# A change to a kernel

A Trainium2 kernel in Tile for eight cores. Each change is traced through the code before it is run; then its result is given, and at the end why.

## The inputs

From the reference program:

~~~python
kernel_name = 'mk_adaln_attn_ffn_d1_seqx_r4_a5fdd5'
~~~

The reference program's inputs, by name, type and shape, before any split over the cores:

~~~text
x: bfloat16 [8, 256, 512]
cond_2048: bfloat16 [8, 512]
L0_cond_b: bfloat16 [512]
L0_attn_qkv_w: bfloat16 [1536, 512]
L0_attn_qkv_b: bfloat16 [1536]
L0_attn_out_w: bfloat16 [512, 512]
L0_attn_out_b: bfloat16 [512]
L0_attn_alibi_slopes: bfloat16 [16]
L0_cond2_Wq: bfloat16 [256, 256]
L0_cond2_Wk: bfloat16 [256, 256]
L0_cond2_Wv: bfloat16 [256, 256]
L0_cond2_b: bfloat16 [1]
L0_ffn_gate_cp: bfloat16 [8134]
L0_ffn_up_cp: bfloat16 [8134]
L0_ffn_down_cp: bfloat16 [8134]
~~~

## The kernel

This version passes the check below.

~~~python
import numpy as np
import ml_dtypes
import concourse.bass as bass
import concourse.tile as tile
from concourse import mybir
BF = mybir.dt.bfloat16
F32 = mybir.dt.float32
I32 = mybir.dt.int32
AF = mybir.ActivationFunctionType
OP = mybir.AluOpType
AX = mybir.AxisListType
NPB = ml_dtypes.bfloat16
NCTRL = 8134
NSAMP = 2048 * 512
PADL = 16
NEG = -1.0e9
NEG2 = -1.0e30
WG = 12
WD = 24
RD = 256
ET = mybir.EngineType
ENG = (ET.PE, ET.Activation, ET.DVE)
LIM = 80.0
def input_shard_spec():
    return {"x": (("core_a", "core_b", "hbm"), None, None)}
def _spline_tables():
    t = np.linspace(0.0, NCTRL - 1.0, NSAMP, dtype=np.float64)
    i = np.clip(np.floor(t).astype(np.int64), 0, NCTRL - 2)
    f = (t - i).astype(np.float32).astype(np.float64)
    w = 0.5 * np.stack(
        [-f + 2 * f**2 - f**3, 2 - 5 * f**2 + 3 * f**3, f + 4 * f**2 - 3 * f**3, -(f**2) + f**3], 0
    )
    idx = np.stack([np.clip(i + k, 0, NCTRL - 1) for k in (-1, 0, 1, 2)], 0)
    def family(L, rank, wbase, W):
        R = NSAMP // L
        A = np.zeros((R, L, W))
        rows = np.repeat(np.arange(R), L)
        cols = np.tile(np.arange(L), R)
        for k in range(4):
            c = idx[k] - wbase[rows]
            assert c.min() >= 0 and c.max() < W, (c.min(), c.max())
            np.add.at(A, (rows, cols, c), w[k])
        M = A.transpose(1, 0, 2).reshape(L, R * W)
        _, vec = np.linalg.eigh(M @ M.T)
        B = vec[:, ::-1][:, :rank]
        G = np.einsum("lk,rlw->rwk", B, A)
        return B, G
    r8 = (np.arange(8) * 4067) // 4
    rows = np.arange(2048)
    core, q = rows // 256, rows % 256
    wb = r8[core] + 127 * (q // 32) + 4 * (q % 32) - 3
    B, G = family(512, 128, wb, WG)
    rows = np.arange(512)
    core, q = rows // 64, rows % 64
    wbd = r8[core] + 254 * (q // 16) + 16 * (q % 16) - 4
    Bd, Gd = family(2048, RD, wbd, WD)
    Bt = B.reshape(4, 128, 128).transpose(1, 0, 2)
    Gt = G.reshape(8, 2, 128, WG, 128).transpose(0, 2, 1, 3, 4)
    Bdt = Bd.reshape(16, 128, RD).transpose(1, 0, 2)
    Gdt = Gd.reshape(8, 64, WD, RD)
    return [np.ascontiguousarray(a).astype(NPB) for a in (Bt, Gt, Bdt, Gdt)]
def kernel(tc, ins, outs):
    nc = tc.nc
    out = outs[0]
    pe, dve, act, pool, sp = nc.tensor, nc.vector, nc.scalar, nc.gpsimd, nc.sync
    PS = bass.MemoryType.PSUM
    Bt, Gt, Bdt, Gdt = _spline_tables()
    B_c = nc.inline_tensor(Bt, name="splB")
    G_c = nc.inline_tensor(Gt, name="splG")
    Bd_c = nc.inline_tensor(Bdt, name="splBd")
    Gd_c = nc.inline_tensor(Gdt, name="splGd")
    ident_c = nc.inline_tensor(np.eye(128).astype(NPB), name="identc")
    cst = np.zeros((128, 1028))
    ms = np.where(np.arange(128)[None, :] > np.arange(128)[:, None], NEG, 0.0)
    cst[:, 0:128] = ms
    cst[:, 128:256] = ms.T
    cst[0::32, 256:512] = 1
    cst[1::32, 256:512] = np.arange(256)
    cst[0, 512:640] = 1
    cst[0, 768:1024] = -np.arange(256)
    cst[1, 768:1024] = 1
    cst[:, 1024:1028] = np.kron(np.eye(4), np.ones((32, 1)))
    cst[0, 640 + 17 : 768 : 32] = 1
    cst_c = nc.inline_tensor(cst.astype(NPB), name="cstc")
    zero_c = nc.inline_tensor(np.zeros((3, PADL)).astype(NPB), name="zeroc")
    kq = np.zeros((128, 2), np.float32)
    kq[16::32, 0] = -1.0
    kq[17::32, 1] = 1.0
    kq_c = nc.inline_tensor(kq, name="kqc")
    pid = nc.partition_id()
    cnt = [0]
    def nm(s):
        cnt[0] += 1
        return f"{s}{cnt[0]}"
    def mm(o, l, r, st, sp_, **k):
        pe.matmul(o, l, r, start=st, stop=sp_, **k)
    with (
        tc.tile_pool(name="const", bufs=1) as cp,
        tc.tile_pool(name="work", bufs=1) as wp,
        tc.tile_pool(name="ppool", bufs=5) as pp,
        tc.tile_pool(name="p2pool", bufs=2) as p2,
        tc.tile_pool(name="dram", bufs=1, space=bass.MemoryType.DRAM) as dp,
    ):
        ident = cp.tile([128, 128], BF, name="ident")
        vecs = wp.tile([32, 128], BF, name="vecs")
        vecb = wp.tile([12, 128], BF, name="vecb")
        x_sb = wp.tile([128, 2, 512], BF, name="x_sb")
        w_sb = [wp.tile([128, 4, 512], BF, name=f"w_sb{a}") for a in range(4)]
        sl_sb = wp.tile([1, 16], BF, name="sl_sb")
        lsl = wp.tile([128, 4, 128], BF, name="lsl")
        vb_sb = wp.tile([128, 512], BF, name="vb_sb")
        cst_sb = cp.tile([128, 1028], BF, name="cst_sb")
        maskS, maskT, ek = cst_sb[:, 0:128], cst_sb[:, 128:256], cst_sb[:, 256:512]
        e0, e17 = cst_sb[:, 512:640], cst_sb[:, 640:768]
        prow, e4 = cst_sb[:, 768:1024], cst_sb[:, 1024:1028]
        kq_sb = cp.tile([128, 2], F32, name="kq_sb")
        mrow = wp.tile([128, 512], BF, name="mrow")
        b2_sb = wp.tile([1, 1], BF, name="b2_sb")
        obt = wp.tile([128, 512], BF, name="obt")
        brow = wp.tile([128, 512], BF, name="brow")
        w2 = wp.tile([128, 3, 2, 256], BF, name="w2")
        g_sb = wp.tile([128, 2, WG, 128], BF, name="g_sb")
        gd_sb = wp.tile([64, WD, RD], BF, name="gd_sb")
        b_sb = cp.tile([128, 4, 128], BF, name="b_sb")
        bd_sb = cp.tile([128, 16, RD], BF, name="bd_sb")
        win = wp.tile([128, 2, 2, WG], BF, name="win")
        wind = wp.tile([64, WD], BF, name="wind")
        xT = [wp.tile([128, 263], BF, name=f"xT{d}") for d in range(4)]
        nmx = [wp.tile([128, 2, 4, 32], BF, name=f"nmx{g}") for g in range(4)]
        w2T = wp.tile([128, 2, 2, 16, 32], BF, name="w2T")
        wvT = wp.tile([128, 2, 256], BF, name="wvT")
        v2 = [wp.tile([128, 16, 32], BF, name=f"v2{t}") for t in range(4)]
        vN = [wp.tile([128, 16, 33], BF, name=f"vN{t}") for t in range(2)]
        cond = ins["cond_2048"]
        wv = ins["L0_attn_qkv_w"][:, :].rearrange("(a p) d -> p a d", p=128)
        LP = NCTRL + 2 * PADL
        cpd = dp.tile([3, LP], BF, name="cpd")
        sp.dma_start(out=ident[:], in_=ident_c[:, :])
        act.dma_start(out=vecs[0:32, :], in_=cond[:, :].rearrange("k (a p) -> (k a) p", p=128))
        act.dma_start(out=vecb[0:4, :], in_=ins["L0_cond_b"][:].rearrange("(a p) -> a p", p=128))
        act.dma_start(out=vecb[4:12, :], in_=ins["L0_attn_qkv_b"][0:1024].rearrange("(a p) -> a p", p=128))
        sp.dma_start(out=x_sb[:], in_=ins["x"][0].rearrange("(a p) d -> p a d", p=128))
        for a in range(2):
            sp.dma_start(out=w_sb[a][:], in_=wv[:, 4 * a : 4 * a + 4, :])
        sp.dma_start(out=cst_sb[:], in_=cst_c[:, :])
        sp.dma_start(out=w_sb[2][:], in_=wv[:, 8:12, :])
        sp.dma_start(
            out=vb_sb[:], in_=ins["L0_attn_qkv_b"][1024:1536].rearrange("(o d) -> o d", o=1).to_broadcast([128, 512])
        )
        for n, k in enumerate(("L0_cond2_Wq", "L0_cond2_Wk", "L0_cond2_Wv")):
            sp.dma_start(out=w2[:, n], in_=ins[k][:, :].rearrange("(a p) d -> p a d", p=128))
        sp.dma_start(out=w_sb[3][:], in_=ins["L0_attn_out_w"][:, :].rearrange("(a p) d -> p a d", p=128))
        sp.dma_start(out=kq_sb[:], in_=kq_c[:, :])
        sp.dma_start(out=b2_sb[:], in_=ins["L0_cond2_b"][:].rearrange("(o d) -> o d", o=1))
        for n, k in enumerate(("L0_ffn_gate_cp", "L0_ffn_up_cp", "L0_ffn_down_cp")):
            pool.dma_start(out=cpd[n : n + 1, PADL : PADL + NCTRL], in_=ins[k][:].rearrange("(o d) -> o d", o=1))
        for o in (0, PADL + NCTRL):
            pool.dma_start(out=cpd[:, o : o + PADL], in_=zero_c[:, :])
        pool.dma_start(out=mrow[:], in_=cond[bass.ds(pid, 1), :].to_broadcast([128, 512]))
        boff = (pid * 4067) // 4
        def window(n, off, dims):
            a = cpd[n : n + 1, bass.ds(boff + off, 1)]
            return bass.AP(a.tensor, a.offset, dims)
        sched = tc.manual_schedule(engines={ET.PE, ET.Activation, ET.DVE, ET.Pool, ET.SP})
        vt = wp.tile([128, 32], F32, name="vt")
        vb = wp.tile([128, 12], F32, name="vb")
        qbs = wp.tile([128, 4], F32, name="qbs")
        cT = [wp.tile([128, 256], BF, name=f"cT{d}") for d in range(4)]
        diag = [wp.tile([128, 8, 128], BF, name=f"diag{d}") for d in range(4)]
        wT = [wp.tile([128, 4, 512], BF, name=f"wT{g}") for g in range(4)]
        qkT = wp.tile([128, 2, 4, 256], BF, name="qkT")
        mqk = wp.tile([128, 8], F32, name="mqk")
        mpr = wp.tile([128, 4], BF, name="mpr")
        nsl = wp.tile([1, 16], F32, name="nsl")
        bnd = wp.tile([1, 16], F32, name="bnd")
        bmx = wp.tile([1, 1], F32, name="bmx")
        flagA = wp.tile([1, 1], I32, name="flagA")
        flagB = wp.tile([1, 1], I32, name="flagB")
        R_sb = wp.tile([128, 4, 256], BF, name="R_sb")
        oT = [wp.tile([128, 256], BF, name=f"oT{g}") for g in range(4)]
        x2b = [wp.tile([128, 512], BF, name=f"x2b{t}") for t in range(2)]
        x2f = [wp.tile([128, 512], F32, name=f"x2f{t}") for t in range(2)]
        q2 = [wp.tile([128, 512], BF, name=f"q2{g}") for g in range(4)]
        k2 = [wp.tile([128, 512], BF, name=f"k2{g}") for g in range(4)]
        kbt = wp.tile([128, 512], BF, name="kbt")
        qbt = [wp.tile([128, 512], BF, name=f"qbt{g}") for g in range(4)]
        nmx2 = wp.tile([128, 4, 4, 32], BF, name="nmx2")
        y_sb = [wp.tile([128, 4, 64], BF, name=f"y_sb{g}") for g in range(4)]
        mine = wp.tile([128, 640], BF, name="mine")
        every = wp.tile([128, 8, 640], BF, name="every")
        mmax = wp.tile([128, 1], F32, name="mmax")
        m1 = wp.tile([128, 1], F32, name="m1")
        cmx = wp.tile([1, 1], F32, name="cmx")
        bb = wp.tile([1, 1], F32, name="bb")
        crow = wp.tile([1, 512], F32, name="crow")
        dg = [wp.tile([128, WG, 2, 128], BF, name=f"dg{t}") for t in range(2)]
        dd_ = wp.tile([64, WD, 64], BF, name="dd_")
        sc = float(1.0 / np.sqrt(32.0))
        with (
            sched,
            tc.tile_pool(name="psA", bufs=2, space=PS) as psA,
            tc.tile_pool(name="psB", bufs=4, space=PS) as psB,
        ):
            def pair(shape=(128, 2, 512), dtype=F32):
                return psA.tile(list(shape), dtype, tag="pair", name=nm("pair"))
            def acc(shape=(128, 512), dtype=F32):
                return psB.tile(list(shape), dtype, tag="acc", name=nm("acc"))
            for d in range(4):
                dve.memset(xT[d][:, 0:7], 0.0)
            dve.memset(w2T[:], 0.0)
            pool.memset(lsl[:], 0.0)
            pool.memset(obt[:], 0.0)
            pool.memset(brow[:], 0.0)
            for t in range(2):
                pool.memset(vN[t][:, :, 32:33], 1.0)
            slo = ins["L0_attn_alibi_slopes"][:].rearrange("(o g j) -> o g j", o=1, g=4)
            for r in range(2):
                sp.dma_start(out=lsl[r : r + 1, :, r:128:32], in_=slo)
            sp.dma_start(out=sl_sb[:], in_=ins["L0_attn_alibi_slopes"][:].rearrange("(o h) -> o h", o=1))
            sp.dma_start(out=obt[0:1, :], in_=ins["L0_attn_out_b"][:].rearrange("(o d) -> o d", o=1))
            sp.dma_start(out=b_sb[:], in_=B_c[:, :, :])
            sp.dma_start(out=bd_sb[:], in_=Bd_c[:, :, :])
            for n in range(2):
                for t in range(2):
                    pool.dma_start(
                        out=win[:, n, t, :], in_=window(n, PADL - 3 + 508 * t, [[127, 4], [4, 32], [1, WG]])
                    )
            pool.dma_start(out=wind[:], in_=window(2, PADL - 4, [[254, 4], [16, 16], [1, WD]]))
            pool.dma_start(out=g_sb[:], in_=G_c[bass.ds(pid, 1), :, :, :, :].rearrange("o p a w k -> p (o a) w k"))
            pool.dma_start(out=gd_sb[:], in_=Gd_c[bass.ds(pid, 1), :, :, :].rearrange("o p w k -> p (o w) k"))
            for t in range(2):
                for c in range(0, WG, 4):
                    pool.tensor_tensor(
                        out=dg[t][:, c : c + 4],
                        in0=ident[:].unsqueeze(1).unsqueeze(1).to_broadcast([128, 4, 2, 128]),
                        in1=win[:, :, t, c : c + 4].rearrange("p n c -> p c n").unsqueeze(3).to_broadcast([128, 4, 2, 128]),
                        op=OP.mult,
                    )
            for c in range(0, WD, 8):
                pool.tensor_tensor(
                    out=dd_[:, c : c + 8],
                    in0=ident[0:64, 0:64].unsqueeze(1).to_broadcast([64, 8, 64]),
                    in1=wind[:, c : c + 8].unsqueeze(2).to_broadcast([64, 8, 64]),
                    op=OP.mult,
                )
            for t in range(4):
                pool.memset(v2[t][:, :, 16:32], 1.0)
            for g in range(4):
                pool.memset(nmx[g][:], 0.0)
            pool.memset(nmx2[:], 0.0)
            warm = pair((128, 8, 128), F32)
            for w in range(8):
                mm(warm[:, w], ident[:], ident[:], w % 4 == 0, w % 4 == 3, skip_group_check=True)
            psv = acc((128, 32), BF)
            pe.transpose(psv[:], vecs[:], ident[0:32, 0:32])
            dve.tensor_copy(out=vt[:], in_=psv[:])
            def dg1(eng, d, k):
                o, s = diag[d][:, k], vt[:, 4 * k + d : 4 * k + d + 1]
                if eng is act:
                    act.mul(out=o, in_=ident[:], mul=s)
                else:
                    eng.tensor_scalar(out=o, in0=ident[:], scalar1=s, scalar2=None, op0=OP.mult)
            for k in range(8):
                dg1(dve, 0, k)
                dg1(act, 1, k)
            for hf in range(2):
                ps = acc((128, 2, 256), BF)
                for d in range(2):
                    for t in range(2):
                        c0 = (2 * hf + d) * 128
                        pe.transpose(ps[:, d, t * 128 : (t + 1) * 128], x_sb[:, t, c0 : c0 + 128], ident[:])
                for d in range(2):
                    if hf == 0:
                        dve.tensor_copy(out=xT[d][:, 7:263], in_=ps[:, d])
                    else:
                        act.copy(out=xT[2 + d][:, 7:263], in_=ps[:, d])
            psb = acc((128, 12), BF)
            pe.transpose(psb[:], vecb[:], ident[0:12, 0:12])
            for k in range(8):
                dg1(dve, 2, k)
            for k in range(4):
                dg1(dve, 3, k)
                dg1(act, 3, 4 + k)
            dve.tensor_copy(out=vb[:], in_=psb[:])
            def conv(hf):
                ps = acc((128, 2, 256))
                for dd in range(2):
                    d = 2 * hf + dd
                    for k in range(8):
                        mm(ps[:, dd], diag[d][:, k], xT[d][:, k : k + 256], k == 0 and dd == 0, k == 7,
                           skip_group_check=True)
                for dd in range(2):
                    d = 2 * hf + dd
                    dve.tensor_scalar(out=cT[d][:], in0=ps[:, dd], scalar1=vb[:, d : d + 1], scalar2=None, op0=OP.add)
            def wtrans(g, engs):
                for hf in range(2):
                    ps = acc((128, 2, 512), BF)
                    for dd in range(2):
                        d = 2 * hf + dd
                        for o in range(4):
                            pe.transpose(
                                ps[:, dd, o * 128 : (o + 1) * 128], w_sb[g][:, o, d * 128 : (d + 1) * 128], ident[:]
                            )
                    dst = wT[g][:, 2 * hf : 2 * hf + 2]
                    if engs[hf] is act:
                        act.copy(out=dst, in_=ps[:])
                    else:
                        dve.tensor_copy(out=dst, in_=ps[:])
            wtrans(0, (act, act))
            conv(0)
            wtrans(1, (act, dve))
            conv(1)
            ps = pair((128, 4, 256))
            for g in range(4):
                mm(ps[:, g], lsl[:, g], prow, g % 2 == 0, True, skip_group_check=True)
            act.copy(out=R_sb[:], in_=ps[:])
            dve.tensor_scalar(out=qbs[:], in0=vb[:, 4:8], scalar1=sc, scalar2=None, op0=OP.mult)
            def qk(g):
                ps = acc((128, 2, 256))
                for n in range(2):
                    for d in range(4):
                        mm(ps[:, n], wT[n][:, d, g * 128 : (g + 1) * 128], cT[d][:], n == 0 and d == 0, d == 3,
                           skip_group_check=True)
                dve.tensor_scalar(
                    out=qkT[:, 0, g], in0=ps[:, 0], scalar1=sc, scalar2=qbs[:, g : g + 1], op0=OP.mult, op1=OP.add
                )
                act.activation(out=qkT[:, 1, g], in_=ps[:, 1], func=AF.Identity, bias=vb[:, 8 + g : 9 + g])
            def vproj(t):
                ps = acc()
                for d in range(4):
                    mm(ps[:], cT[d][:, t * 128 : (t + 1) * 128], wT[2][:, d], d == 0, d == 3)
                dve.tensor_tensor(
                    out=vN[t][:, :, 0:32], in0=ps[:].rearrange("p (h e) -> p h e", h=16),
                    in1=vb_sb[:].rearrange("p (h e) -> p h e", h=16), op=OP.add,
                )
            def smax(g):
                pr = [pair(), pair()]
                for main in (True, False):
                    for q in range(2):
                        w = 128 * (q + 1)
                        for j in range(4):
                            r = 32 * j
                            o = pr[j // 2][:, j % 2, 128 * q : 128 + 256 * q]
                            if main:
                                mm(o, qkT[r : r + 32, 0, g, q * 128 : (q + 1) * 128], qkT[r : r + 32, 1, g, 0:w], q == 0,
                                   False, skip_group_check=True, tile_position=(r, 0))
                            else:
                                mm(o, R_sb[r : r + 32, g, 128 * q : 128 * q + 128], ek[r : r + 32, 0:w], False, False,
                                   skip_group_check=True, tile_position=(r, 0))
                for p in range(2):
                    for j in range(2):
                        mm(pr[p][:, j, 0:512].rearrange("p (a b) -> p a b", a=2)[:, :, 0:128], ident[:],
                           maskS.unsqueeze(1).to_broadcast([128, 2, 128]), False, True, skip_group_check=True)
                    for q in range(2):
                        dve.tensor_reduce(
                            out=nmx[g][:, q, 2 * p : 2 * p + 2, 0], in_=pr[p][:, :, 128 * q : 128 + 256 * q],
                            axis=AX.X, op=OP.max, negate=True,
                        )
            def rows(g):
                ps = acc((128, 256), BF)
                for q in range(2):
                    pe.transpose(
                        ps[:, q * 128 : (q + 1) * 128], nmx[g][:, q].rearrange("p j e -> p (j e)"), ident[:]
                    )
                dve.tensor_tensor(out=R_sb[:, g], in0=ps[:], in1=R_sb[:, g], op=OP.add)
            def probs(g, into=None):
                pr = [pair(), pair()]
                for main in (True, False):
                    for k in range(2):
                        for j in range(4):
                            r = 32 * j
                            o = pr[j // 2][:, j % 2, 256 * k : 256 + 128 * k]
                            lo = qkT[r : r + 32, 1, g, k * 128 : (k + 1) * 128] if main else ek[r : r + 32, k * 128 : (k + 1) * 128]
                            ro = qkT[r : r + 32, 0, g, 128 * k : 256] if main else R_sb[r : r + 32, g, 128 * k : 256]
                            mm(o, lo, ro, main and k == 0, False, skip_group_check=True, tile_position=(r, 0))
                pts = []
                for p in range(2):
                    for j in range(2):
                        mm(pr[p][:, j, 0:512].rearrange("p (a b) -> p a b", a=2)[:, :, 0:128], ident[:],
                           maskT.unsqueeze(1).to_broadcast([128, 2, 128]), False, True, skip_group_check=True)
                    pT = into[p] if into else pp.tile([128, 2, 384], BF, tag="pT", name=nm("pT"))
                    act.activation(out=pT[:], in_=pr[p][:, :, 0:384], func=AF.Exp)
                    pts.append(pT)
                return pts
            def pvals(g, pts):
                pv = acc((128, 2, 4, 33))
                for j in range(4):
                    pT = pts[j // 2][:, j % 2]
                    for q, k, c in ((0, 0, 0), (1, 0, 128), (1, 1, 256)):
                        mm(pv[:, q, j], pT[:, c : c + 128], vN[k][:, 4 * g + j], j == 0 and c == 0, j == 3 and c == 256,
                           skip_group_check=True)
                rc = p2.tile([128, 2, 4], F32, tag="rc", name=nm("rc"))
                dve.reciprocal(out=rc[:], in_=pv[:, :, :, 32])
                on = p2.tile([128, 2, 4, 32], BF, tag="on", name=nm("on"))
                dve.tensor_tensor(
                    out=on[:], in0=pv[:, :, :, 0:32], in1=rc[:].unsqueeze(3).to_broadcast([128, 2, 4, 32]), op=OP.mult
                )
                return on
            def otrans(g, on):
                ps = acc((128, 256), BF)
                for q in range(2):
                    pe.transpose(ps[:, q * 128 : (q + 1) * 128], on[:, q].rearrange("p h e -> p (h e)"), ident[:])
                dve.tensor_copy(out=oT[g][:], in_=ps[:])
            def w2trans(n):
                ps = acc((128, 2, 256), BF)
                for o in range(2):
                    for c in range(2):
                        pe.transpose(
                            ps[:, c, o * 128 : (o + 1) * 128], w2[:, n, o, c * 128 : (c + 1) * 128], ident[:]
                        )
                if n < 2:
                    for c in range(2):
                        act.copy(out=w2T[:, n, c, :, 0:16], in_=ps[:, c, :].rearrange("p (h e) -> p h e", h=16))
                else:
                    act.copy(out=wvT[:], in_=ps[:])
            def spl_gate(t):
                ps = acc((128, 2, 128))
                for c in range(WG):
                    mm(ps[:].rearrange("p n i -> p (n i)"), g_sb[:, t, c], dg[t][:, c].rearrange("p n i -> p (n i)"),
                       c == 0, c == WG - 1)
                dve.tensor_copy(out=mine[:, 0:512].rearrange("p (n t i) -> p n t i", n=2, t=2)[:, :, t, :], in_=ps[:])
            def spl_down():
                ps = acc((128, 2, 64))
                for c in range(WD):
                    for k in range(2):
                        mm(ps[:, k], gd_sb[:, c, k * 128 : (k + 1) * 128], dd_[:, c], c == 0 and k == 0,
                           c == WD - 1, skip_group_check=True)
                dve.tensor_copy(out=mine[:, 512:640].rearrange("p (k h) -> p k h", k=2), in_=ps[:])
            def maskterms():
                dve.tensor_reduce(out=mmax[:], in_=mrow[:], axis=AX.X, op=OP.max)
                dve.tensor_scalar(out=flagB[:], in0=mmax[0:1, :], scalar1=1.0, scalar2=None, op0=OP.is_equal)
                dve.tensor_scalar(out=m1[:], in0=mmax[:], scalar1=1.0, scalar2=0.25, op0=OP.is_equal, op1=OP.mult)
                for o, i in ((crow, mrow[0:1, :]), (cmx, mmax[0:1, :])):
                    dve.tensor_scalar(out=o[:], in0=i, scalar1=-1.0, scalar2=1.0, op0=OP.mult, op1=OP.add)
                    dve.tensor_scalar(out=o[:], in0=o[:], scalar1=NEG2, scalar2=None, op0=OP.mult)
                dve.scalar_tensor_tensor(
                    out=bb[:], in0=m1[0:1, :], scalar=4.0, in1=b2_sb[:], op0=OP.mult, op1=OP.mult
                )
                dve.tensor_scalar(
                    out=brow[0:1, :], in0=crow[:], scalar1=cmx[:], scalar2=bb[:], op0=OP.subtract, op1=OP.add
                )
            def bound_max():
                dve.tensor_scalar(out=nsl[:], in0=sl_sb[:], scalar1=-255.0, scalar2=0.0, op0=OP.mult, op1=OP.max)
                dve.tensor_reduce(
                    out=mqk[:], in_=qkT[:].rearrange("p n g q -> p (n g) q"), axis=AX.X, op=OP.max,
                    apply_absolute_value=True,
                )
                dve.tensor_tensor(out=mpr[:], in0=mqk[:, 0:4], in1=mqk[:, 4:8], op=OP.mult)
            def bound_flag():
                ps = acc((1, 16))
                for g in range(4):
                    mm(ps[:, 4 * g : 4 * g + 4], mpr[:, g : g + 1], e4, g == 0, g == 3, skip_group_check=True)
                dve.tensor_tensor(out=bnd[:], in0=ps[:], in1=nsl[:], op=OP.add)
                dve.tensor_reduce(out=bmx[:], in_=bnd[:], axis=AX.X, op=OP.max)
                dve.tensor_scalar(out=flagA[:], in0=bmx[:], scalar1=LIM, scalar2=None, op0=OP.is_le)
            for g in range(4):
                qk(g)
            P, O = {}, {}
            P[0] = probs(0)
            bound_max()
            wtrans(2, (dve, act))
            vproj(0)
            vproj(1)
            bound_flag()
            maskterms()
            for n in range(3):
                w2trans(n)
            wtrans(3, (act, dve))
            safeA = nc.values_load(flagA[0:1, 0:1], engines=ENG, min_val=0, max_val=1)
            rowB = nc.values_load(flagB[0:1, 0:1], engines=ENG, min_val=0, max_val=1)
            with tc.If(safeA < 1):
                for g in range(4):
                    smax(g)
                    rows(g)
                probs(0, P[0])
            P[1] = probs(1)
            O[0] = pvals(0, P[0])
            P[2] = probs(2)
            ps = acc()
            mm(ps[:], e17, brow[:], True, True)
            act.activation(out=kbt[:], in_=ps[:], func=AF.Identity, bias=kq_sb[:, 0:1])
            spl_gate(0)
            otrans(0, O[0])
            O[1] = pvals(1, P[1])
            P[3] = probs(3)
            for g in range(4):
                act.activation(out=qbt[g][:], in_=x_sb[:, 0], func=AF.Identity, scale=0.0, bias=kq_sb[:, 1:2])
            spl_gate(1)
            otrans(1, O[1])
            O[2] = pvals(2, P[2])
            O[3] = pvals(3, P[3])
            otrans(2, O[2])
            x2p = [acc(), acc()]
            for t in range(2):
                mm(x2p[t][:], ident[:], x_sb[:, t], True, False)
                mm(x2p[t][:], e0, obt[:], False, False)
            otrans(3, O[3])
            for g in range(4):
                for t in range(2):
                    mm(x2p[t][:], oT[g][:, t * 128 : (t + 1) * 128], wT[3][:, g], False, g == 3)
            dve.tensor_copy(out=x2b[0][:], in_=x2p[0][:])
            act.copy(out=x2b[1][:], in_=x2p[1][:])
            dve.tensor_copy(out=x2f[0][:], in_=x2p[0][:])
            act.copy(out=x2f[1][:], in_=x2p[1][:])
            spl_down()
            with tc.collective(replica_groups=[list(range(8))], shared_outs=[every[:]], sems=1) as cc:
                (recv,) = cc.sems
                inc = cc.remote_dma_broadcast_einops(every[:], mine[:], remote_sem=recv, repeat="R p f -> S p R f")
                cc.wait_inc(recv, inc, acquire=[every[:]])
            def qk2q(g):
                ps = acc()
                for c in range(2):
                    mm(ps[:], w2T[:, 0, c, 4 * g : 4 * g + 4, :].rearrange("p h e -> p (h e)"), x2b[c][:], c == 0, c == 1)
                dve.scalar_tensor_tensor(out=q2[g][:], in0=ps[:], scalar=m1[:], in1=qbt[g][:], op0=OP.mult, op1=OP.add)
            def qk2k(g, first=False):
                ps = acc()
                if first:
                    mm(ps[:], e17, brow[:], True, False)
                for c in range(2):
                    mm(ps[:], w2T[:, 1, c, 4 * g : 4 * g + 4, :].rearrange("p h e -> p (h e)"), x2b[c][:],
                       c == 0 and not first, c == 1)
                if first:
                    act.activation(out=k2[g][:], in_=ps[:], func=AF.Identity, bias=kq_sb[:, 0:1])
                else:
                    dve.tensor_tensor(out=k2[g][:], in0=ps[:], in1=kbt[:], op=OP.add)
            def vproj2(hh):
                ps = acc((128, 2, 256))
                for j in range(2):
                    t = 2 * hh + j
                    for c in range(2):
                        mm(ps[:, j], x2b[c][:, t * 128 : (t + 1) * 128], wvT[:, c], j == 0 and c == 0, c == 1,
                           skip_group_check=True)
                for j in range(2):
                    dve.tensor_copy(out=v2[2 * hh + j][:, :, 0:16], in_=ps[:, j].rearrange("p (h e) -> p h e", h=16))
            def s2max(g):
                for j in range(4):
                    r = 32 * j
                    for t in range(2):
                        ps = pair()
                        for i in range(2):
                            mm(ps[:, i], q2[g][r : r + 32, (2 * t + i) * 128 : (2 * t + i + 1) * 128],
                               k2[g][r : r + 32, :], True, True, tile_position=(r, 0))
                        dve.tensor_reduce(out=nmx2[:, 2 * t : 2 * t + 2, j, 16], in_=ps[:], axis=AX.X, op=OP.max)
                ps = acc((128, 512), BF)
                for t in range(4):
                    pe.transpose(ps[:, t * 128 : (t + 1) * 128], nmx2[:, t].rearrange("p j e -> p (j e)"), ident[:])
                dve.tensor_tensor(out=qbt[g][:], in0=ps[:], in1=qbt[g][:], op=OP.add)
            pT2, pvt = {}, {}
            def s2(u):
                g, k, hp = u // 8, (u // 2) % 4, u % 2
                ps = pair()
                for j in range(2):
                    r = 32 * (2 * hp + j)
                    mm(ps[:, j], k2[g][r : r + 32, k * 128 : (k + 1) * 128], q2[g][r : r + 32, :], True, True,
                       tile_position=(r, 0))
                pT = pp.tile([128, 2, 512], BF, tag="pT2", name=nm("p2T"))
                act.activation(out=pT[:], in_=ps[:], func=AF.Exp)
                pT2[u] = pT
            def pv2(u):
                g, k = u // 8, (u // 2) % 4
                if u % 2 == 0:
                    return
                if k == 0:
                    pvt[g] = acc()
                for h in range(4):
                    mm(pvt[g][32 * h : 32 * h + 32, :], v2[k][:, 4 * g + h], pT2[u - 1 + h // 2][:, h % 2], k == 0,
                       k == 3, skip_group_check=True, tile_position=(0, 32 * h))
                if u % 8 == 7:
                    o2 = p2.tile([128, 512], BF, tag="o2", name=nm("o2"))
                    if g < 3:
                        dve.tensor_copy(out=o2[:], in_=pvt[g][:])
                    else:
                        dve.tensor_copy(out=o2[:, 0:256], in_=pvt[g][:, 0:256])
                        act.copy(out=o2[:, 256:512], in_=pvt[g][:, 256:512])
                    pvt[g] = o2
            def yfin(g):
                ps = acc((128, 4, 4, 32), BF)
                for t in range(4):
                    pe.transpose(ps[:, t].rearrange("p h e -> p (h e)"), pvt[g][:, t * 128 : (t + 1) * 128], ident[:])
                rc = p2.tile([128, 4, 4], F32, tag="rc2", name=nm("rc2"))
                dve.reciprocal(out=rc[:], in_=ps[:, :, :, 16])
                dve.tensor_tensor(
                    out=y_sb[g][:].rearrange("p t (h e) -> p t h e", h=4),
                    in0=ps[:, :, :, 0:16],
                    in1=rc[:].unsqueeze(3).to_broadcast([128, 4, 4, 16]),
                    op=OP.mult,
                )
            F = {}
            def ffn_in(g):
                ps = acc((128, 64))
                for t in range(4):
                    mm(ps[:], b_sb[:, t], y_sb[g][:, t], t == 0, t == 3)
                F[g] = wp.tile([128, 64], BF, name=f"xt{g}")
                dve.tensor_copy(out=F[g][:], in_=ps[:])
            def chunk(g, h):
                ps = [acc(), acc()]
                for n in range(2):
                    for i in range(8):
                        r, t = 4 * h + i // 2, i % 2
                        mm(ps[n][:, 64 * i : 64 * i + 64], every[:, r, n * 256 + t * 128 : n * 256 + t * 128 + 128],
                           F[g][:], i == 0, i == 7, skip_group_check=True)
                sg = p2.tile([128, 512], BF, tag="sg", name=nm("sg"))
                it = p2.tile([128, 512], BF, tag="it", name=nm("it"))
                if g < 3:
                    hh = p2.tile([128, 512], BF, tag="h", name=nm("h"))
                    act.activation(out=sg[:], in_=ps[0][:], func=AF.Tanh, scale=0.5)
                    dve.scalar_tensor_tensor(out=hh[:], in0=sg[:], scalar=1.0, in1=ps[0][:], op0=OP.add, op1=OP.mult)
                else:
                    hh = sg
                    act.activation(out=sg[:], in_=ps[0][:], func=AF.Silu)
                dve.tensor_tensor(out=it[:], in0=hh[:], in1=ps[1][:], op=OP.mult)
                F[g, h] = it
            def down(g, h):
                if h == 0:
                    F[g, "y"] = acc((128, 2, 64))
                for i in range(8):
                    for k in range(2):
                        mm(F[g, "y"][:, k], bd_sb[:, 8 * h + i, k * 128 : (k + 1) * 128], F[g, h][:, 64 * i : 64 * i + 64],
                           h == 0 and i == 0 and k == 0, h == 1 and i == 7, skip_group_check=True)
                if h == 1:
                    F[g, "yb"] = wp.tile([128, 2, 64], BF, name=f"y2b{g}")
                    dve.tensor_scalar(
                        out=F[g, "yb"][:], in0=F[g, "y"][:], scalar1=0.5 if g < 3 else 1.0, scalar2=None, op0=OP.mult
                    )
            def fin(g):
                pb = 64 * (g % 2)
                pr = slice(pb, pb + 64)
                ps = acc()
                for k in range(2):
                    mm(ps[pr, :].rearrange("p (r h) -> p r h", r=8), F[g, "yb"][:, k],
                       every[:, :, 512 + 64 * k : 576 + 64 * k], k == 0, k == 1, tile_position=(0, pb))
                if g % 2 == 0:
                    F["o"] = wp.tile([128, 512], BF, name=f"fo{g}"), wp.tile([128, 8, 512], BF, name=f"allo{g}")
                fo, allo = F["o"]
                dve.tensor_tensor(out=fo[pr, :], in0=ps[pr, :], in1=x2f[g // 2][pr, :], op=OP.add)
                with tc.collective(replica_groups=[list(range(8))], shared_outs=[allo[pr]], sems=1) as cc:
                    (recv,) = cc.sems
                    inc = cc.remote_dma_broadcast_einops(allo[pr], fo[pr, :], remote_sem=recv, repeat="R p f -> S p R f")
                    cc.wait_inc(recv, inc, acquire=[allo[pr]])
                for q in range(2):
                    sp.dma_start(
                        out=out[4 * q : 4 * q + 4, 64 * g : 64 * g + 64, :].rearrange("r p d -> p r d"),
                        in_=allo[pr, 4 * q : 4 * q + 4],
                    )
            with tc.If(rowB > 0):
                for g in range(4):
                    qk2q(g)
                    qk2k(g)
                    s2max(g)
            qk2k(0, True)
            qk2q(0)
            vproj2(0)
            ex = {u: [] for u in range(40)}
            ex[0].append(lambda: vproj2(1))
            for g in range(1, 4):
                u = (2, 8, 16)[g - 1]
                ex[u].append(lambda g=g: qk2q(g))
                ex[u + 1].append(lambda g=g: qk2k(g))
            for g in range(3):
                u = 8 * g + 10
                ex[u].append(lambda g=g: yfin(g))
                ex[u + 1].append(lambda g=g: ffn_in(g))
                for h in range(2):
                    ex[u + 2 + h].append(lambda g=g, h=h: chunk(g, h))
                    ex[u + 4 + h].append(lambda g=g, h=h: down(g, h))
                ex[u + 6].append(lambda g=g: fin(g))
            for u in range(34):
                if u < 32:
                    s2(u)
                if u >= 2:
                    pv2(u - 2)
                for f in ex[u]:
                    f()
            yfin(3)
            ffn_in(3)
            chunk(3, 0)
            chunk(3, 1)
            down(3, 0)
            down(3, 1)
            fin(3)
~~~

## The check

Each version is built for the chip and then run in the instruction-level simulator with its race detector on. The run must end, and the outputs must be finite and agree with the reference within bounds. A version can fail by a data race, a semaphore race, a deadlock, NaN or inf, wrong values, a read of memory that it has not written, or a refusal by the build. The simulator fills memory that was never written with NaN and refuses most reads of bytes that still belong to an earlier tile. Tile gives a tile its slot at its first write; tiles of one tag take their slots in the order in which the code first writes them, while other ready work may be reordered; a deadlock over slots is found when the kernel is built.

## Change 1, to the kernel above

~~~diff
--- before.py
+++ after.py
@@ -142,6 +142,8 @@
         sp.dma_start(out=x_sb[:], in_=ins["x"][0].rearrange("(a p) d -> p a d", p=128))
         for a in range(2):
             sp.dma_start(out=w_sb[a][:], in_=wv[:, 4 * a : 4 * a + 4, :])
+        sp.dma_start(out=kq_sb[:], in_=kq_c[:, :])
+        sp.dma_start(out=b2_sb[:], in_=ins["L0_cond2_b"][:].rearrange("(o d) -> o d", o=1))
         sp.dma_start(out=cst_sb[:], in_=cst_c[:, :])
         sp.dma_start(out=w_sb[2][:], in_=wv[:, 8:12, :])
         sp.dma_start(
@@ -150,8 +152,6 @@
         for n, k in enumerate(("L0_cond2_Wq", "L0_cond2_Wk", "L0_cond2_Wv")):
             sp.dma_start(out=w2[:, n], in_=ins[k][:, :].rearrange("(a p) d -> p a d", p=128))
         sp.dma_start(out=w_sb[3][:], in_=ins["L0_attn_out_w"][:, :].rearrange("(a p) d -> p a d", p=128))
-        sp.dma_start(out=kq_sb[:], in_=kq_c[:, :])
-        sp.dma_start(out=b2_sb[:], in_=ins["L0_cond2_b"][:].rearrange("(o d) -> o d", o=1))
         for n, k in enumerate(("L0_ffn_gate_cp", "L0_ffn_up_cp", "L0_ffn_down_cp")):
             pool.dma_start(out=cpd[n : n + 1, PADL : PADL + NCTRL], in_=ins[k][:].rearrange("(o d) -> o d", o=1))
         for o in (0, PADL + NCTRL):
@@ -249,8 +249,10 @@
                 pool.memset(nmx[g][:], 0.0)
             pool.memset(nmx2[:], 0.0)
             warm = pair((128, 8, 128), F32)
-            for w in range(8):
-                mm(warm[:, w], ident[:], ident[:], w % 4 == 0, w % 4 == 3, skip_group_check=True)
+            def warmup(n):
+                for w in range(n):
+                    mm(warm[:, w % 8], ident[:], ident[:], True, True, skip_group_check=True)
+            warmup(10)
             psv = acc((128, 32), BF)
             pe.transpose(psv[:], vecs[:], ident[0:32, 0:32])
             dve.tensor_copy(out=vt[:], in_=psv[:])
@@ -274,6 +276,7 @@
                         dve.tensor_copy(out=xT[d][:, 7:263], in_=ps[:, d])
                     else:
                         act.copy(out=xT[2 + d][:, 7:263], in_=ps[:, d])
+            warmup(10)
             psb = acc((128, 12), BF)
             pe.transpose(psb[:], vecb[:], ident[0:12, 0:12])
             for k in range(8):
@@ -307,9 +310,24 @@
                     else:
                         dve.tensor_copy(out=dst, in_=ps[:])
             wtrans(0, (act, act))
+            def maskterms():
+                dve.tensor_reduce(out=mmax[:], in_=mrow[:], axis=AX.X, op=OP.max)
+                dve.tensor_scalar(out=flagB[:], in0=mmax[0:1, :], scalar1=1.0, scalar2=None, op0=OP.is_equal)
+                dve.tensor_scalar(out=m1[:], in0=mmax[:], scalar1=1.0, scalar2=0.25, op0=OP.is_equal, op1=OP.mult)
+                for o, i in ((crow, mrow[0:1, :]), (cmx, mmax[0:1, :])):
+                    dve.tensor_scalar(out=o[:], in0=i, scalar1=-1.0, scalar2=1.0, op0=OP.mult, op1=OP.add)
+                    dve.tensor_scalar(out=o[:], in0=o[:], scalar1=NEG2, scalar2=None, op0=OP.mult)
+                dve.scalar_tensor_tensor(
+                    out=bb[:], in0=m1[0:1, :], scalar=4.0, in1=b2_sb[:], op0=OP.mult, op1=OP.mult
+                )
+                dve.tensor_scalar(
+                    out=brow[0:1, :], in0=crow[:], scalar1=cmx[:], scalar2=bb[:], op0=OP.subtract, op1=OP.add
+                )
+            maskterms()
             conv(0)
             wtrans(1, (act, dve))
             conv(1)
+            wtrans(2, (act, dve))
             ps = pair((128, 4, 256))
             for g in range(4):
                 mm(ps[:, g], lsl[:, g], prow, g % 2 == 0, True, skip_group_check=True)
@@ -426,19 +444,6 @@
                         mm(ps[:, k], gd_sb[:, c, k * 128 : (k + 1) * 128], dd_[:, c], c == 0 and k == 0,
                            c == WD - 1, skip_group_check=True)
                 dve.tensor_copy(out=mine[:, 512:640].rearrange("p (k h) -> p k h", k=2), in_=ps[:])
-            def maskterms():
-                dve.tensor_reduce(out=mmax[:], in_=mrow[:], axis=AX.X, op=OP.max)
-                dve.tensor_scalar(out=flagB[:], in0=mmax[0:1, :], scalar1=1.0, scalar2=None, op0=OP.is_equal)
-                dve.tensor_scalar(out=m1[:], in0=mmax[:], scalar1=1.0, scalar2=0.25, op0=OP.is_equal, op1=OP.mult)
-                for o, i in ((crow, mrow[0:1, :]), (cmx, mmax[0:1, :])):
-                    dve.tensor_scalar(out=o[:], in0=i, scalar1=-1.0, scalar2=1.0, op0=OP.mult, op1=OP.add)
-                    dve.tensor_scalar(out=o[:], in0=o[:], scalar1=NEG2, scalar2=None, op0=OP.mult)
-                dve.scalar_tensor_tensor(
-                    out=bb[:], in0=m1[0:1, :], scalar=4.0, in1=b2_sb[:], op0=OP.mult, op1=OP.mult
-                )
-                dve.tensor_scalar(
-                    out=brow[0:1, :], in0=crow[:], scalar1=cmx[:], scalar2=bb[:], op0=OP.subtract, op1=OP.add
-                )
             def bound_max():
                 dve.tensor_scalar(out=nsl[:], in0=sl_sb[:], scalar1=-255.0, scalar2=0.0, op0=OP.mult, op1=OP.max)
                 dve.tensor_reduce(
@@ -458,62 +463,61 @@
             P, O = {}, {}
             P[0] = probs(0)
             bound_max()
-            wtrans(2, (dve, act))
-            vproj(0)
-            vproj(1)
-            bound_flag()
-            maskterms()
             for n in range(3):
                 w2trans(n)
-            wtrans(3, (act, dve))
+            wtrans(3, (act, act))
+            vproj(0)
+            bound_flag()
             safeA = nc.values_load(flagA[0:1, 0:1], engines=ENG, min_val=0, max_val=1)
             rowB = nc.values_load(flagB[0:1, 0:1], engines=ENG, min_val=0, max_val=1)
+            vproj(1)
             with tc.If(safeA < 1):
                 for g in range(4):
                     smax(g)
                     rows(g)
                 probs(0, P[0])
+            x2p = []
+            def resid():
+                for t in range(2):
+                    x2p.append(acc())
+                    mm(x2p[t][:], ident[:], x_sb[:, t], True, False)
+                    mm(x2p[t][:], e0, obt[:], False, False)
+            def oproj(g):
+                for t in range(2):
+                    mm(x2p[t][:], oT[g][:, t * 128 : (t + 1) * 128], wT[3][:, g], False, g == 3)
             P[1] = probs(1)
             O[0] = pvals(0, P[0])
-            P[2] = probs(2)
             ps = acc()
             mm(ps[:], e17, brow[:], True, True)
             act.activation(out=kbt[:], in_=ps[:], func=AF.Identity, bias=kq_sb[:, 0:1])
             spl_gate(0)
+            P[2] = probs(2)
             otrans(0, O[0])
             O[1] = pvals(1, P[1])
+            resid()
+            for g in range(2):
+                act.activation(out=qbt[g][:], in_=x_sb[:, 0], func=AF.Identity, scale=0.0, bias=kq_sb[:, 1:2])
             P[3] = probs(3)
-            for g in range(4):
-                act.activation(out=qbt[g][:], in_=x_sb[:, 0], func=AF.Identity, scale=0.0, bias=kq_sb[:, 1:2])
-            spl_gate(1)
+            oproj(0)
             otrans(1, O[1])
             O[2] = pvals(2, P[2])
+            oproj(1)
+            otrans(2, O[2])
             O[3] = pvals(3, P[3])
-            otrans(2, O[2])
-            x2p = [acc(), acc()]
-            for t in range(2):
-                mm(x2p[t][:], ident[:], x_sb[:, t], True, False)
-                mm(x2p[t][:], e0, obt[:], False, False)
+            for g in range(2, 4):
+                act.activation(out=qbt[g][:], in_=x_sb[:, 0], func=AF.Identity, scale=0.0, bias=kq_sb[:, 1:2])
+            oproj(2)
             otrans(3, O[3])
-            for g in range(4):
-                for t in range(2):
-                    mm(x2p[t][:], oT[g][:, t * 128 : (t + 1) * 128], wT[3][:, g], False, g == 3)
+            oproj(3)
             dve.tensor_copy(out=x2b[0][:], in_=x2p[0][:])
             act.copy(out=x2b[1][:], in_=x2p[1][:])
-            dve.tensor_copy(out=x2f[0][:], in_=x2p[0][:])
-            act.copy(out=x2f[1][:], in_=x2p[1][:])
-            spl_down()
-            with tc.collective(replica_groups=[list(range(8))], shared_outs=[every[:]], sems=1) as cc:
-                (recv,) = cc.sems
-                inc = cc.remote_dma_broadcast_einops(every[:], mine[:], remote_sem=recv, repeat="R p f -> S p R f")
-                cc.wait_inc(recv, inc, acquire=[every[:]])
-            def qk2q(g):
-                ps = acc()
+            def qk2q(g, ps=None):
+                ps = acc() if ps is None else ps
                 for c in range(2):
                     mm(ps[:], w2T[:, 0, c, 4 * g : 4 * g + 4, :].rearrange("p h e -> p (h e)"), x2b[c][:], c == 0, c == 1)
                 dve.scalar_tensor_tensor(out=q2[g][:], in0=ps[:], scalar=m1[:], in1=qbt[g][:], op0=OP.mult, op1=OP.add)
-            def qk2k(g, first=False):
-                ps = acc()
+            def qk2k(g, first=False, ps=None):
+                ps = acc() if ps is None else ps
                 if first:
                     mm(ps[:], e17, brow[:], True, False)
                 for c in range(2):
@@ -541,7 +545,7 @@
                             mm(ps[:, i], q2[g][r : r + 32, (2 * t + i) * 128 : (2 * t + i + 1) * 128],
                                k2[g][r : r + 32, :], True, True, tile_position=(r, 0))
                         dve.tensor_reduce(out=nmx2[:, 2 * t : 2 * t + 2, j, 16], in_=ps[:], axis=AX.X, op=OP.max)
-                ps = acc((128, 512), BF)
+                ps = pair((128, 512), BF)
                 for t in range(4):
                     pe.transpose(ps[:, t * 128 : (t + 1) * 128], nmx2[:, t].rearrange("p j e -> p (j e)"), ident[:])
                 dve.tensor_tensor(out=qbt[g][:], in0=ps[:], in1=qbt[g][:], op=OP.add)
@@ -594,13 +598,13 @@
                 dve.tensor_copy(out=F[g][:], in_=ps[:])
             def chunk(g, h):
                 ps = [acc(), acc()]
+                sg = p2.tile([128, 512], BF, tag="sg", name=nm("sg"))
+                it = p2.tile([128, 512], BF, tag="it", name=nm("it"))
                 for n in range(2):
                     for i in range(8):
                         r, t = 4 * h + i // 2, i % 2
                         mm(ps[n][:, 64 * i : 64 * i + 64], every[:, r, n * 256 + t * 128 : n * 256 + t * 128 + 128],
                            F[g][:], i == 0, i == 7, skip_group_check=True)
-                sg = p2.tile([128, 512], BF, tag="sg", name=nm("sg"))
-                it = p2.tile([128, 512], BF, tag="it", name=nm("it"))
                 if g < 3:
                     hh = p2.tile([128, 512], BF, tag="h", name=nm("h"))
                     act.activation(out=sg[:], in_=ps[0][:], func=AF.Tanh, scale=0.5)
@@ -629,52 +633,86 @@
                 for k in range(2):
                     mm(ps[pr, :].rearrange("p (r h) -> p r h", r=8), F[g, "yb"][:, k],
                        every[:, :, 512 + 64 * k : 576 + 64 * k], k == 0, k == 1, tile_position=(0, pb))
-                if g % 2 == 0:
-                    F["o"] = wp.tile([128, 512], BF, name=f"fo{g}"), wp.tile([128, 8, 512], BF, name=f"allo{g}")
-                fo, allo = F["o"]
+                fo, allo = fos[g // 2], allos[g // 2]
                 dve.tensor_tensor(out=fo[pr, :], in0=ps[pr, :], in1=x2f[g // 2][pr, :], op=OP.add)
-                with tc.collective(replica_groups=[list(range(8))], shared_outs=[allo[pr]], sems=1) as cc:
-                    (recv,) = cc.sems
-                    inc = cc.remote_dma_broadcast_einops(allo[pr], fo[pr, :], remote_sem=recv, repeat="R p f -> S p R f")
-                    cc.wait_inc(recv, inc, acquire=[allo[pr]])
+                inc = cc.remote_dma_broadcast_einops(
+                    allo[pr], fo[pr, :], remote_sem=cc.sems[1 + g], repeat="R p f -> S p R f"
+                )
+                cc.wait_inc(cc.sems[1 + g], inc, acquire=[allo[pr]])
                 for q in range(2):
                     sp.dma_start(
                         out=out[4 * q : 4 * q + 4, 64 * g : 64 * g + 64, :].rearrange("r p d -> p r d"),
                         in_=allo[pr, 4 * q : 4 * q + 4],
                     )
+            def gather_coef():
+                inc = cc.remote_dma_broadcast_einops(every[:], mine[:], remote_sem=cc.sems[0], repeat="R p f -> S p R f")
+                cc.wait_inc(cc.sems[0], inc, acquire=[every[:]])
+            zer = cp.tile([128, 32], BF, name="zer")
+            pool.memset(zer[:], 0.0)
+            def keepwarm(g, n):
+                for _ in range(n):
+                    mm(pvt[g][0:32, :], zer[:], cst_sb[:, 0:512], False, False, skip_group_check=True, tile_position=(0, 0))
             with tc.If(rowB > 0):
                 for g in range(4):
-                    qk2q(g)
-                    qk2k(g)
+                    qk2q(g, pair((128, 512)))
+                    qk2k(g, False, pair((128, 512)))
                     s2max(g)
             qk2k(0, True)
             qk2q(0)
-            vproj2(0)
-            ex = {u: [] for u in range(40)}
-            ex[0].append(lambda: vproj2(1))
-            for g in range(1, 4):
-                u = (2, 8, 16)[g - 1]
-                ex[u].append(lambda g=g: qk2q(g))
-                ex[u + 1].append(lambda g=g: qk2k(g))
-            for g in range(3):
-                u = 8 * g + 10
-                ex[u].append(lambda g=g: yfin(g))
-                ex[u + 1].append(lambda g=g: ffn_in(g))
-                for h in range(2):
-                    ex[u + 2 + h].append(lambda g=g, h=h: chunk(g, h))
-                    ex[u + 4 + h].append(lambda g=g, h=h: down(g, h))
-                ex[u + 6].append(lambda g=g: fin(g))
-            for u in range(34):
-                if u < 32:
-                    s2(u)
-                if u >= 2:
-                    pv2(u - 2)
-                for f in ex[u]:
-                    f()
-            yfin(3)
-            ffn_in(3)
-            chunk(3, 0)
-            chunk(3, 1)
-            down(3, 0)
-            down(3, 1)
-            fin(3)
+            act.copy(out=x2f[1][:], in_=x2p[1][:])
+            dve.tensor_copy(out=x2f[0][:], in_=x2p[0][:])
+            fos = [wp.tile([128, 512], BF, name=f"fo{t}") for t in range(2)]
+            allos = [wp.tile([128, 8, 512], BF, name=f"allo{t}") for t in range(2)]
+            with tc.collective(
+                replica_groups=[list(range(8))], shared_outs=[every[:], allos[0][:], allos[1][:]], sems=5
+            ) as cc:
+                ex = {u: [] for u in range(40)}
+                def at(u, f, *a):
+                    ex[u].append(lambda: f(*a))
+                at(1, vproj2, 1)
+                at(1, spl_gate, 1)
+                at(3, spl_down)
+                at(3, gather_coef)
+                at(5, qk2q, 1)
+                at(5, qk2k, 1)
+                at(7, keepwarm, 0, 2)
+                at(9, qk2q, 2)
+                at(9, qk2k, 2)
+                at(11, yfin, 0)
+                at(11, qk2q, 3)
+                at(13, ffn_in, 0)
+                at(13, qk2k, 3)
+                at(15, chunk, 0, 0)
+                at(17, chunk, 0, 1)
+                at(19, yfin, 1)
+                at(19, down, 0, 0)
+                at(21, ffn_in, 1)
+                at(21, down, 0, 1)
+                at(23, fin, 0)
+                at(23, chunk, 1, 0)
+                at(25, chunk, 1, 1)
+                at(27, yfin, 2)
+                at(27, down, 1, 0)
+                at(29, ffn_in, 2)
+                at(29, down, 1, 1)
+                at(31, fin, 1)
+                at(31, chunk, 2, 0)
+                vproj2(0)
+                for u in range(34):
+                    if u < 32:
+                        s2(u)
+                    if u >= 2:
+                        pv2(u - 2)
+                    for f in ex[u]:
+                        f()
+                chunk(2, 1)
+                yfin(3)
+                down(2, 0)
+                ffn_in(3)
+                down(2, 1)
+                chunk(3, 0)
+                fin(2)
+                chunk(3, 1)
+                down(3, 0)
+                down(3, 1)
+                fin(3)
~~~

### Trace

**Step 1, the hunks in order.**
- The `kq_sb` and `b2_sb` loads move earlier on the SP queue.
- `warmup(n)` replaces the warm loop. It is called twice on one `pair` tile, with start True for each matmul.
- `maskterms` moves up, between `wtrans(0)` and `conv(0)`. `wtrans(2)` moves to just after `conv(1)`.
- `w2trans`, `wtrans(3)`, `vproj` and `bound_flag` are reordered around the two `values_load` calls.
- `resid` and `oproj` spread the `x2p` accumulation over the attention groups. The `qbt` fills are split.
- The `x2f` copies, `spl_gate(1)`, `spl_down` and the coefficient gather move later.
- `qk2q` and `qk2k` accept a PSUM tile. Inside `If(rowB > 0)` they and the transposes of `s2max` use tag `pair`.
- `sg` and `it` are declared earlier in `chunk`.
- Five collectives become one with `sems=5`. `fos`, `allos`, `zer` and `keepwarm` are new, and the tail schedule is rewritten.

**Step 2, warmup.** Does the held `warm` tile block a pair slot? Between the two calls only `acc` tiles are written. The first later pair tile is the one for `R_sb`. For w = 0, 4 and 9, `w % 8` gives 0, 4 and 1, all within eight 512-byte pieces over two banks. Each start clears bits only, and nobody reads `warm`. Its last accessor is the second call, so the slot is then free.

**Step 3, maskterms moved up.** It reads `mrow` (Pool DMA) and `b2_sb` (SP DMA), both issued earlier. It writes `brow[0:1, :]` after `pool.memset(brow[:], 0.0)`, which precedes it in the code, and Tile makes that write-after-write wait. `m1`, `flagB`, `cmx`, `bb` and `crow` are declared above. The loads of `flagA` and `flagB` still follow their writers: `bound_flag()` stands immediately before `values_load`.

**Step 4, attention order and the pT slots (5).** `P[0]` and `P[1]` take 4. `pvals(0, P[0])` stands before `P[2]`, which then makes 4 again. `pvals(1, P[1])` stands before `P[3]`. At most 4 are live. `on` has 2 slots, and `otrans(g)` always precedes the write of `O[g+2]`.

**Step 5, x2p held in acc (4 slots).** `resid()` takes two banks. Do the rest fit in two? `otrans(1)`, `pvals(2)`, `otrans(2)`, `pvals(3)` and `otrans(3)` each have their DVE reader issued before the next tile but one is needed. `oproj(0)` reads `oT[0]` after `otrans(0)`; `oproj(3)` follows `otrans(3)` and carries stop. The first matmul has start True and the rest False. The PSUM page of the Trainium skill says a start clears only its own bank and quadrants, so intervening tiles in other banks leave the partial sums alone. After that, `qk2k(0, True)` and `qk2q(0)` make 4. Their readers and the `x2f` copies come next on ACT and DVE, so PE at `vproj2(0)` waits only for work already issued.

**Step 6, the If branch.** `qk2q(g, pair((128, 512)))` is one bank in a two-bank slot; so is the bf16 transpose tile. Each pair tile is read by DVE before the third one is written. The branch takes no acc slots, while `x2p` stays live across it. `q2[0]` and `k2[0]` are then rewritten outside. `qbt[2]` and `qbt[3]` are filled before `oproj(2)`, ahead of the branch.

**Step 7, the loop by hand, acc.**
- u=1: `vproj2(1)` and `spl_gate(1)`, each evacuated by DVE.
- u=3: `pv2(1)` opens `pvt[0]`; `spl_down` follows.
- u=5: `qk2q(1)` and `qk2k(1)`, well before `s2(8)`. `qk2q(2)` and `qk2k(2)` at 9 precede `s2(16)`; `qk2k(3)` at 13 precedes `s2(24)`.
- u=11: `pvt[1]`, `yfin(0)`, `qk2q(3)`.
- u=15 and 17: `chunk` takes two beside `pvt[1]`. `pv2(15)` at u=17 copies `pvt[1]` to `o2`.
- u=19: `pvt[2]`, `yfin(1)` and `F[0,"y"]`, the last held to u=21 beside `ffn_in(1)`.
- u=23: `pvt[2]`, `fin(0)` and two for `chunk(1,0)`, exactly 4. `F[0,"y"]` was read at u=21.
- u=31: `pvt[3]`, `fin(1)` and two for `chunk(2,0)`, again 4. `chunk(2,1)` waits for readers already in the ACT and DVE queues; `pv2(31)` precedes it.
- Tail: `down(2,0)` holds one, `ffn_in(3)` takes one, `down(2,1)` ends the first. `chunk(3,0)`, `fin(2)` and `chunk(3,1)` then rotate.

No wait points to a later instruction.

**Step 8, p2 slots (2).** `it` for (0,0) is read at u=19 and (0,1) at u=21, both before `chunk(1,0)` at 23. (1,0) and (1,1) are read at 27 and 29, before 31. `down(2,0)` precedes `chunk(3,0)` and `down(2,1)` precedes `chunk(3,1)`. `o2` of g is read by `yfin(g)` two ticks after it is written. Moving the `tile()` calls of `sg` and `it` changes nothing, since slots come at the first write.

**Step 9, keepwarm(0, 2) at u=7.** By then `pv2(1)`, `pv2(3)` and `pv2(5)` have run, so `pvt[0]` is still the PSUM tile; `o2` replaces it at u=9. The lhsT is zero [128, 32], and the moving operand `cst_sb[:, 0:512]` is loaded and finite (-1e9 at the extreme). Start False on bits set by k=0 adds zero to partitions 0–31. `tile_position=(0, 0)` matches h=0 of `pv2`, with the same row tile, so no two row tiles meet in that bank. `zer` is written by `pool.memset` before use, a legal Pool write to SBUF.

**Step 10, the merged collective.** `mine` is complete: `spl_gate(0)` early, `spl_gate(1)` at u=1, `spl_down` at u=3, then `gather_coef`. `every` is first read at u=15, behind `acquire=[every[:]]`. Five semaphores serve five transfers: index 0 for the gather, `1 + g` for `fin(g)`, up to 4. No wait can be met by another transfer's increment. The halves `allo[0:64]` and `allo[64:128]` are disjoint, each acquired by its own wait and then read by SP. `fin(0)` reads `x2f[0]`, written before the block. `cc`, `fos` and `allos` are bound before any call of the closures. Whether the builder restricts other engine work or a partial `acquire` inside an open collective block is not shown, and the Trainium skill does not say. All eight cores issue the transfers in one order.

**Step 11, space in bytes.** Const 11600, work 167854 including `fo`, `allo`, `xt` and `y2b`, `ppool` 17920, `p2pool` 9408: 206782 against about 208 KiB (224 − 16 KiB). The slack is about 6 KiB and growth is 64 bytes for `zer`. PSUM stays 2×2 + 4 = 8 banks.

**Step 12, weighing.** No fault followed from the printed lines. The riskiest new access is the read of `every` in `chunk` and of `allo` by SP while the collective is still open; `cc.wait_inc(cc.sems[0], inc, acquire=[every[:]])` and its counterpart in `fin` close it. The residual risk is a rule for the open block, or a slot cycle missed in step 7. The forecast is a pass.

Verdict before the run: it passes the check (chance of passing: 76 in 100).

### Result

The version passed the check.

## Why change 1 passed

A near version deadlocked:

~~~text
concourse.bass_interp.DeadlockException: Deadlock detected!
Tile acc77_978 (needed by I-977, BassTileConditionalBlock from kernel.py::655) is waiting for a slot of tag 'acc' of pool 'psB' (bufs=4); only 2 of that tag's slots are held (by acc62_883, acc63_886), but this control-flow block can't start until as many are free as its body uses.
If the tiles on a line above must be live at the same time, raise bufs= for their tag or give some of them another tag.
Core 0, ins I-1163, InstMatmult from kernel.py::96 deadlocked waiting for instruction I-977, BassTileConditionalBlock from kernel.py::655 to start in instruction I-1163
[cut]
~~~

From that version to this one:

~~~diff
--- before.py
+++ after.py
@@ -512,11 +512,11 @@
             dve.tensor_copy(out=x2b[0][:], in_=x2p[0][:])
             act.copy(out=x2b[1][:], in_=x2p[1][:])
-            def qk2q(g):
-                ps = acc()
+            def qk2q(g, ps=None):
+                ps = acc() if ps is None else ps
                 for c in range(2):
                     mm(ps[:], w2T[:, 0, c, 4 * g : 4 * g + 4, :].rearrange("p h e -> p (h e)"), x2b[c][:], c == 0, c == 1)
                 dve.scalar_tensor_tensor(out=q2[g][:], in0=ps[:], scalar=m1[:], in1=qbt[g][:], op0=OP.mult, op1=OP.add)
-            def qk2k(g, first=False):
-                ps = acc()
+            def qk2k(g, first=False, ps=None):
+                ps = acc() if ps is None else ps
                 if first:
                     mm(ps[:], e17, brow[:], True, False)
@@ -655,6 +655,6 @@
             with tc.If(rowB > 0):
                 for g in range(4):
-                    qk2q(g)
-                    qk2k(g)
+                    qk2q(g, pair((128, 512)))
+                    qk2k(g, False, pair((128, 512)))
                     s2max(g)
             qk2k(0, True)
~~~

The change most easily breaks at the slots of tag `acc` around `with tc.If(rowB > 0):`. `resid()` opens two `x2p` tiles, and their last readers, `act.copy(out=x2f[1][:], in_=x2p[1][:])` and the DVE copy, now come after the branch. Two of four `acc` slots are therefore held across it.

The message states the deciding rule: a conditional block cannot start until as many slots of a tag are free as its body uses. In the near version `qk2q(g)` and `qk2k(g)` allocate eight `acc` tiles in the body, while two are held by `acc62_883` and `acc63_886`. Counting the `nm` calls in the order of the code gives the numbers 62 and 63 to the two `x2p` tiles and 77 to the first `acc` tile of the body. The two free slots are not enough, and the release lies behind the block.

This version passes `pair((128, 512))` to both calls, and `s2max` transposes into `ps = pair((128, 512), BF)`. The body takes no `acc` slot, so `x2p` may stay live. In the kernel before the change all four `x2p` copies preceded the branch, so the body's `acc` tiles could wait for readers already traced. The other branch, under `safeA`, uses `acc` in `rows(g)` but precedes `resid()`.

On a chip. No chip run of this version is shown, and a pass in the simulator leaves that open.

The trace in hindsight. The forecast was right. Step 6 decided it: "The branch takes no acc slots, while `x2p` stays live across it" is the fact that the near version lacked. It did not state the rule that a block starts only when as many slots are free as its body uses, which the message supplies.

Step 8 is false in one place: "`o2` of g is read by `yfin(g)` two ticks after it is written". This holds for g = 0, 1, 2 (9 to 11, 17 to 19, 25 to 27), but for g = 3 it is written at u=33 and read after the loop.

Step 10 left open how an open collective block behaves. The run settles that the builder accepts this one. Here `wait_inc` itself holds no engine; the later accesses to its `acquire` buffers wait.

To carry over. When a change keeps PSUM tiles live across a conditional block, count the slots of each tag that the block's body uses against the slots still free at its entry, since by the tool's message the block waits until that many are free. The body here writes far more `pair` tiles than the tag's two slots and still passes, because no `pair` slot has to stay held across it.
